# A change to a kernel

A Trainium2 kernel in raw Bass. Each change is traced through the code before it is run; then its result is given, and at the end why.

## The inputs

From the reference program:

~~~python
kernel_name = 'mk_gnn_resnorm_d2_gnn_r8_a703b8'
~~~

The reference program's inputs, by name, type and shape:

~~~text
x: float32 [6250, 160]
src: int32 [200000]
dst: int32 [200000]
edge_attr_16: float32 [200000, 16]
edge_attr_32: float32 [200000, 32]
edge_attr_4: float32 [200000, 4]
node_vec1: float32 [6250, 1]
L0_gnn_W1: float32 [64, 8, 64]
L0_gnn_W2: float32 [32, 8, 64]
L0_gnn_W3: float32 [64, 8, 32]
L0_gnn_W4: float32 [32, 8, 32]
L0_gnn_Wm: float32 [160, 160]
L0_gnn_bm: float32 [160]
L0_gnn_Wu: float32 [320, 160]
L0_gnn_bu: float32 [160]
L1_gnn_Wfc1: float32 [16, 64]
L1_gnn_Wfc2: float32 [64, 192]
L1_gnn_Wsc0: float32 [64, 64]
L1_gnn_Wsc1: float32 [32, 32]
L1_gnn_Wl1_0: float32 [64, 64]
L1_gnn_Wl1_1: float32 [32, 32]
L1_gnn_Wl2_s: float32 [96, 64]
L1_gnn_Wl2_v: float32 [96, 32]
L1_gnn_Wa: float32 [96, 1]
~~~

## The kernel

This version passes the check below. Parts that the changes do not touch are left out, as marked.

~~~python
import concourse.bass as bass
from concourse import mybir
from contextlib import ExitStack
import numpy as np
fp32 = mybir.dt.float32
bf16 = mybir.dt.bfloat16
i32 = mybir.dt.int32
ALU = mybir.AluOpType
ACT = mybir.ActivationFunctionType
AX = mybir.AxisListType
P = 128
N_NODES = 6250
# ... lines 13 to 15 left out
TILES = 1568
# ... lines 17 to 25 left out
VW = 8
EP = 16
EPOCHS = TILES // EP
MASK_PARTS = 4
MASK_TILES = EP // MASK_PARTS
BLOCKS = -(-TILES // P)
SRC_BUCKETS = -(-N_NODES // P)
# ... lines 33 to 40 left out
SPANC = TILES // SPANS
SPAN_PAIRS = SPANC // (2 * EP)
UNITS = SRC_BUCKETS // SPAN_PAIRS
FIRST_UNITS = (UNITS + 1) // 2
QUAD = 4
QUADS = TILES // QUAD
QUAD_EDGES = QUAD * P
# ... lines 48 to 54 left out
        self.name, self.shift, self.by_tile = name, shift, by_tile
# ... lines 56 to 70 left out
def alloc_rank(ctx, nc, g, banks, counts_only, stage="", beside=None):
    R = Rank()
    def sb(n, s, d=fp32):
        return ctx.enter_context(nc.sbuf_tensor(f"{stage}{g.name}_{n}", s, d))
    def sem(n):
        return nc.alloc_semaphore(name=f"{stage}{g.name}_{n}")
# ... lines 77 to 96 left out
        R.count = sb("count", [P, Q, 4, LO])
        R.fresh = sb("fresh", [P, Q, 4, LO])
        R.picked = sb("picked", [P, GROUPS, LO])
        R.pos_f = sb("pos_f", [P, TILES])
# ... lines 101 to 137 left out
        last = nc.vector.tensor_tensor(
            tile[:, par, :, :], R.digits[:, d, bass.ds(step * GROUPS, GROUPS)].unsqueeze(2).broadcast_to([P, GROUPS, size]),
            C["iota"][:, 0:size].unsqueeze(1).broadcast_to([P, GROUPS, size]), ALU.is_equal)
# ... lines 141 to 146 left out
        last = nc.tensor.matmul(R.ps_h[:, q, :, :], hi, lo, start=start and q == 0, stop=stop and q == Q - 1)
    return last
def rank_vector(nc, dve, g, R, C, node, s_node, rounds, counting=True, placing=True):
    done = [0]
    def link(ins):
        done[0] += 1
        ins.then_inc(R.s_dve, 1)
        dve.wait_ge(R.s_dve, done[0])
# ... lines 155 to 193 left out
            last = nc.vector.tensor_tensor(R.count[:, q, :, :], C["own_group"], small[:, 13, :].unsqueeze(1).broadcast_to([P, 4, LO]), ALU.mult)
# ... lines 195 to 199 left out
        first = done[0]
# ... lines 201 to 223 left out
        link(nc.vector.tensor_tensor_reduce(out=R.junk[:, 0:n], in0=R.mask[:, 0:n], in1=values, scale=1.0, scalar=0.0,
                                            op0=ALU.mult, op1=ALU.add, accum_out=out))
# ... lines 226 to 230 left out
            sum_below(R.s_row[:, :], R.ones[:, 0:g.buckets], C["tile_end"][:, c:c + 1], R.tile_last[:, c:c + 1])
# ... lines 232 to 273 left out
        link(nc.vector.tensor_tensor_reduce(out=R.junk[:, :], in0=R.mask[:, :], in1=ones, scale=1.0, scalar=0.0,
                                            op0=ALU.mult, op1=ALU.add, accum_out=R.vtab[:, 0, c:c + 1]))
        link(nc.vector.tensor_tensor_reduce(out=R.junk[:, :], in0=R.mask[:, :], in1=R.ds_row[:, :], scale=1.0, scalar=0.0,
                                            op0=ALU.mult, op1=ALU.add, accum_out=R.vtab[:, 1, c:c + 1]))
# ... lines 278 to 281 left out
def rank_tensor(nc, pe, g, R, C, counting=True, placing=True):
# ... lines 283 to 304 left out
            last = nc.tensor.transpose(R.ps_t[:, q, :], R.onehot_hi[:, par, 4 * q:4 * q + 4, :].rearrange("p g d -> p (g d)"), C["ident16"])
# ... lines 306 to 311 left out
            nc.tensor.matmul(R.ps_eq[:, b, 0:Q, :], C["ident16"], C["not_earlier"], start=True, stop=False)
# ... lines 313 to 338 left out
def rank_scalar(nc, act, g, R, C, D, placing=True):
# ... lines 340 to 384 left out
        "iota": np.tile(np.arange(P, dtype=np.float32), (P, 1)),
        "ident": np.eye(P, dtype=np.float32),
        "not_earlier": np.tile(-(k[:, None] >= k[None, :]).astype(np.float32), (1, Q)),
# ... lines 388 to 403 left out
            out["tile_end"] = (np.arange(P * g.tile_cols, dtype=np.float32) * P + (P - 1)).reshape(P, g.tile_cols)
# ... lines 405 to 407 left out
class Scatter:
    def __init__(self, ctx, nc, s_begun, name, width):
        self.name, self.width = name, width
        self.stage = ctx.enter_context(nc.sbuf_tensor(f"{name}_stage", [P, 2, CHUNK, width], fp32))
        self.place = ctx.enter_context(nc.sbuf_tensor(f"{name}_place", [P, 2, CHUNK], i32))
        self.s_in = [nc.alloc_semaphore(name=f"{name}_in{r}") for r in range(2)]
        self.s_out = [nc.alloc_semaphore(name=f"{name}_out{r}") for r in range(2)]
        self.s_begun = s_begun
        self.s_staged = nc.alloc_semaphore(name=f"{name}_staged")
def load_attributes(engine, S, parts, t, r, size=CHUNK):
# ... lines 418 to 450 left out
def load_rank_constants(nc, ctx, sem, A, ident, ident16, iota, first, stage=""):
    G0, G1 = A["groupings"]
    def sb(n, s, d=fp32):
        return ctx.enter_context(nc.sbuf_tensor(stage + n, s, d))
    iota16 = sb("iota16", [P, LO], bf16)
    if not first:
        not_earlier32 = sb("not_earlier32", [P, Q * P])
        not_earlier = sb("not_earlier", [P, Q * P], bf16)
        tile_end = sb("tile_end", [P, G0.tile_cols])
    if not first:
        own_group = sb("own_group", [P, 4, LO])
    sums = {n: sb(n, [P, P]) for n in (() if first else ("all_groups", "groups_before", "digits_before"))}
    visit_no = {g.name: sb("visit_" + g.name, [P, g.cols]) for g in (() if first else (G0, G1))}
    s_const, s_made = sem(stage + "s_const"), sem(stage + "s_made")
    consts = [] if first else [(own_group, A["own_group"].rearrange("p (g l) -> p g l", l=LO))]
    consts += [(sums[n], A[n]) for n in sums] + [(visit_no[n], A["visit_" + n]) for n in visit_no]
    consts += [(ident, A["ident"]), (iota, A["iota"])] if first else [(not_earlier32, A["not_earlier"]), (tile_end, A["tile_end"])]
    def load(sp):
        for tile, dram in consts:
            sp.dma_start(tile[:], dram).then_inc(s_const, 16)
    def make(dve):
        dve.wait_ge(s_const, 16 * len(consts))
        if first:
            nc.vector.tensor_copy(ident16[:, :], ident[:, :]).then_inc(s_made, 1)
# ... lines 475 to 490 stand in the diff
    VG = 4
# ... lines 492 to 501 left out
    with outer:
        def sb_in(ctx, stage=""):
            return lambda n, s, d=fp32: ctx.enter_context(nc.sbuf_tensor(stage + n, s, d))
        def ps_in(ctx, stage=""):
            return lambda n, s, d=fp32: ctx.enter_context(nc.psum_tensor(stage + n, s, d))
        def sem_in(ctx, stage=""):
            return lambda n: ctx.enter_context(nc.semaphore(stage + n))
        sb = sb_in(outer)
# ... lines 510 to 513 left out
        ident = sb("ident", [P, P])
        ident16 = sb("ident16", [P, P], bf16)
        iota = sb("iota", [P, P])
        out_of_order = sb("out_of_order", [1, 1], i32)
# ... lines 518 to 530 left out
        def edges_out_of_order(engine):
            return engine.value_load(out_of_order[0:1, 0:1], min_val=0, max_val=4 * SLOTS)
        with nc.cleanup_on_exit(), ExitStack() as ctx:
# ... lines 534 to 540 stand in the diff
            bucket = sb("bucket", [P, TILES], bf16)
            next_place = sb("next_place", [P, SRC_BUCKETS])
            base_i = sb("base_i", [1, EPOCHS], i32)
            neg_at = sb("neg_at", [P, TILES + 2 * EP], bf16)
# ... lines 545 to 567 left out
            def load_rows(sp, n, r):
                flat = rel_rows[bass.ds(n * EP, EP), :].rearrange("(o t) e -> o (t e)", o=1)
                sp.dma_start(rel_row[:, r, :], flat.broadcast_to([P, EP * P])).then_inc(s_rows[r], 16)
            def fill(engine, k):
                row = engine.value_load(fill_i[0:1, k:k + 1], min_val=0, max_val=(GROUPS_MAX - 1) * GROUP_ROWS)
                engine.dma_start(msgs[bass.ds(row, GROUP_ROWS), :].rearrange("(p h j) w -> p h (j w)", p=P, h=2),
                                 zeros[:, :].unsqueeze(1).broadcast_to([P, 2, 2 * MSG])).then_inc(s_filled, 16)
            with ExitStack() as pro:
# ... lines 576 to 595 stand in the diff
                before = sb("before", [P, P])
# ... lines 597 to 607 stand in the diff
                group_no = sb("group_no", [P, GROUPS_MAX])
                past = sb("past", [P, GROUPS_MAX])
                end_col = sb("end_col", [SRC_BUCKETS, 1])
                group_f = sb("group_f", [1, 2, GROUPS_MAX])
# ... lines 612 to 638 stand in the diff
                        for tile, dram in ((w_xy[0:64, 0:512], W1), (w_xy[0:64, 512:768], W3), (w_xy[64:96, 0:512], W2), (w_xy[64:96, 512:768], W4),
# ... lines 640 to 656 left out
                    def _(pool):
                        nc.gpsimd.memset(src_t[:, FULL, :], 0).then_inc(s_blank, 1)
                        nc.gpsimd.memset(dst_t[:, FULL, :], 0).then_inc(s_blank, 1)
                        nc.gpsimd.memset(zeros[:, :], 0.0).then_inc(s_made, 16)
                        nc.gpsimd.memset(stage[:, :, :, :], 1.0)
                    @block.vector
                    def _(dve):
                        nc.vector.memset(w_z[NV:2 * NV, :], 0.0)
                        nc.vector.memset(xz[NV:2 * NV, :], 0.0)
                        nc.vector.memset(ones16[:, :], 1.0).then_inc(s_made, 16)
                        nc.vector.memset(one[:, :], 1.0).then_inc(s_made, 16)
# ... lines 668 to 706 stand in the diff
                        nc.vector.tensor_copy(first_q[:, :], first_f[:, :, :].rearrange("o n (a v) -> o (n a) v", v=QUAD)[:, :, 0])
                        nc.vector.tensor_scalar(base_f[:, :], first_f[:, :, 0], float(NODE_ROWS - P), None, ALU.min).then_inc(s_base, 1)
# ... lines 709 to 723 stand in the diff
                            ins.then_inc(s_small, 1)
                            dve.wait_ge(s_small, done[0])
                        dve.wait_ge(s_counted, SRC_BUCKETS)
# ... lines 727 to 736 left out
                        link(nc.vector.tensor_scalar(next_place[:, :], small[:, 6, :], -1.0, None, ALU.add))
                        link(nc.vector.tensor_scalar(small[0:1, 7, :], small[0:1, 5, :], float(GROUP_ROWS), -float(GROUP_ROWS), ALU.mult, ALU.add))
                        nc.vector.tensor_copy(fill_i[:, :], small[0:1, 7, :]).then_inc(s_ends, 1)
# ... lines 740 to 768 stand in the diff
                        nc.vector.tensor_scalar(past[0:SRC_BUCKETS, :], group_no[0:SRC_BUCKETS, :], end_col[:, 0:1], None, ALU.is_ge).then_inc(s_past, 1)
                        nc.vector.tensor_scalar(group_f[0:1, 1, :], group_no[0:1, :], small[0:1, 5, SRC_BUCKETS - 1:SRC_BUCKETS], None, ALU.is_ge).then_inc(s_group, 1)
                        nc.vector.tensor_scalar(small[0:1, 7, 1:2], small[0:1, 5, SRC_BUCKETS - 1:SRC_BUCKETS], -1.0, None, ALU.add).then_inc(s_group, 1)
                        dve.wait_ge(s_group_ps, 1)
                        dve.wait_ge(s_group, 2)
                        nc.vector.tensor_tensor(group_f[0:1, 0, :], ps_n[0:1, 0:GROUPS_MAX], group_f[0:1, 1, :], ALU.add).then_inc(s_group, 1)
# ... lines 775 to 779 left out
                        nc.vector.tensor_scalar(small[0:1, 7, 2:3], small[0:1, 5, SRC_BUCKETS - 1:SRC_BUCKETS], float(GROUP_UNROLL - 1), None, ALU.add).then_inc(s_group, 1)
                        dve.wait_ge(s_group, 7)
                        nc.vector.tensor_copy(small_i[0:1, 0, 0:1], small[0:1, 7, 2:3]).then_inc(s_group, 1)
                        dve.wait_ge(s_group, 8)
# ... lines 784 to 796 stand in the diff
                        act.wait_ge(s_ends, 1)
                        act.wait_ge(s_made, 16 * 9)
                        for k in range(1, SRC_BUCKETS, 2):
                            fill(act, k)
                    @block.tensor
                    def _(pe):
                        def rows_of(tile, b):
                            rows = P if b < FULL else REST
                            return tile[0:rows, b, :], rows
                        pe.wait_ge(s_bucket_t, 1)
                        for b in range(BLOCKS):
                            cols, rows = rows_of(bucket_t, b)
# ... lines 809 to 811 left out
                        for k in range(SRC_BUCKETS):
                            pe.wait_ge(s_in, k + 1)
                            for b in range(BLOCKS):
                                rows = P if b < FULL else REST
# ... lines 816 to 818 left out
                        pe.wait_ge(s_local_t, 1)
                        pe.wait_ge(s_bucket, 1)
                        for b in range(BLOCKS):
# ... lines 822 to 829 stand in the diff
                        pe.wait_ge(s_neg, 1)
                        for c in range(SPANS):
                            if c:
                                pe.wait_ge(s_neg_at, c)
                            nc.tensor.matmul(ps_w[:, 0:SPANC], all_ones[0:1, :], neg_f[:, :, :].rearrange("o n k -> o (n k)")[:, c * SPANC:(c + 1) * SPANC],
                                             start=True, stop=True).then_inc(s_neg_ps, 1)
# ... lines 836 to 839 left out
            with ExitStack() as main:
# ... lines 841 to 847 left out
                eq = sb("eq2", [P, UNITS, SPANC], bf16)
                off = sb("off2", [P, FIRST_UNITS, SPANC], bf16)
                found = sb("found", [P, SPANC])
                place = sb("place", [P, 2, EP], i32)
                ps_y = [ps(f"ps_y{b}", [P, 512]) for b in range(3)]
                ps_m = [ps(f"ps_m{b}", [P, 512]) for b in range(4)]
                ps_at = ps("ps_at", [P, 512])
                s_blank_y = sem("blank_y")
                s_ones, s_eq, s_run, s_took, s_next = (sem(n) for n in ("ones2", "eq2", "run2", "took2", "next2"))
                s_fresh, s_kept, s_off = sem("fresh2"), sem("kept2"), sem("off2")
# ... lines 858 to 874 left out
                limit = spare[1][:, 2048:2048 + 2 * NODES_OUT].rearrange("o (a q) -> o a q", q=NODES_OUT)
# ... lines 876 to 881 stand in the diff
                    return flat.rearrange("p (b e) -> p b e", e=QUAD_EDGES)
# ... lines 883 to 886 left out
                with nc.Block(no_gpsimd_drain=True) as block:
                    @block.sync
# ... lines 889 to 894 stand in the diff
                                load_rows(sp, t * 2 + r, r)
# ... lines 896 to 907 left out
                    def _(pool):
                        for r in range(2):
                            nc.gpsimd.memset(by_node[:, r, :, :], 0.0).then_inc(s_blank_y, 1)
                        def scatter(t, r, first=False, last=False):
                            n = t * 2 + r
                            if not first:
                                pool.wait_ge(s_out[r], t * (16 * EP))
                                pool.sem_inc(s_begun, 1)
# ... lines 916 to 922 stand in the diff
                                pool.wait_ge(s_mev, n * PAIRS0 + (BANKS + g + 1))
# ... lines 924 to 938 left out
                    def _(dve):
# ... lines 940 to 942 left out
                        bits = eq[:, :, :].bitcast(mybir.dt.uint16)
# ... lines 944 to 946 left out
                        def places(t, at, key, fresh, s, lo, hi):
                            def count(i):
                                if i == 0 and at is not None:
                                    dve.wait_ge(s_took, t * UNITS)
                                    dve.wait_ge(s_next, t * UNITS)
                                    dve.wait_ge(s_kept, t)
                                elif i > 1 or (i and at is not None):
                                    dve.wait_ge(s_took, t * UNITS + (i - 1))
                                    dve.wait_ge(s_next, t * UNITS + (i - 1))
                                if i in (0, FIRST_UNITS):
                                    dve.wait_ge(s_eq, t * 2 + (1 if i == 0 else 2))
                                nc.vector.tensor_tensor_scan(ps_run[:, i % 2, :], ps_one.broadcast_to([P, SPANC]), eq[:, i, :],
                                                             next_place[:, bass.ds(key + i, 1)], ALU.mult, ALU.add).then_inc(s_run, 1)
                            def take(i):
                                if i:
                                    dve.wait_ge(s_took, t * UNITS + i)
                                dve.wait_ge(s_run, t * UNITS + (i + 1))
                                dve.sem_inc(s_begun, 1)
                                nc.vector.copy_predicated(found[:, :], bits[:, i, :], ps_run[:, i % 2, :]).then_inc(s_took, 1)
                                nc.vector.tensor_copy(next_place[:, bass.ds(key + i, 1)], ps_run[:, i % 2, SPANC - 1:SPANC]).then_inc(s_next, 1)
# ... lines 967 to 1015 left out
                        def quad_tables():
                            links = [0]
                            def link(ins):
                                links[0] += 1
                                ins.then_inc(s_quad, 1)
                                dve.wait_ge(s_quad, links[0])
                            src_i, dst_i = quads(nat), quads(flipped)
                            src_f, dst_f = (by_node[:, r, :, :].rearrange("p c w -> p (c w)")[:, 0:4 * QUAD_EDGES].rearrange("p (b e) -> p b e", e=QUAD_EDGES) for r in range(2))
                            parts = ((slice(0, P), slice(0, QB)), (slice(0, QR), slice(QB, QB + 1)))
                            dve.wait_ge(s_attr, EPOCHS * 3)
                            dve.wait_ge(s_src_q, 32)
# ... lines 1027 to 1032 stand in the diff
                            link(nc.vector.memset(one_row[:, :], 1.0))
# ... lines 1034 to 1045 left out
                            link(nc.vector.tensor_tensor(wide[:, 2, 0:QUADS - 1], first_q[:, 1:], first_q[:, 0:QUADS - 1], ALU.subtract))
                            link(nc.vector.tensor_scalar(wide[:, 2, QUADS - 1:QUADS], first_q[:, LAST_QUAD:LAST_QUAD + 1], -1.0, float(N_NODES - 1), ALU.mult, ALU.add))
# ... lines 1048 to 1054 stand in the diff
                            nc.vector.tensor_scalar(split_q[:, 0, :], ps_at[:, 0:QUADS], row_no[:, 0:1], None, ALU.is_le)
                            nc.vector.tensor_scalar(split_q[:, 1, :], ps_at[:, 0:QUADS], row_no[:, 0:1], None, ALU.is_gt)
# ... lines 1057 to 1080 left out
                    def _(act):
# ... lines 1082 to 1103 left out
                        def find(t, r, at, key):
# ... lines 1105 to 1174 left out
                    def _(pe):
# ... lines 1176 to 1185 left out
                        XS, XX, XY, XZ = slice(0, 64), slice(64, 96), slice(96, 128), slice(0, 32)
# ... lines 1187 to 1237 left out
                        for r in range(2):
                            epoch(EPOCHS // 2 - 1, r, ahead=False)
# ... lines 1240 to 1245 stand in the diff
                                if c:
# ... lines 1247 to 1257 left out
        REST = 64 + NV + 1
# ... lines 1259 to 1269 left out
        def ranks(ctx, sem):
            sb, ps = sb_in(ctx, "any_"), ps_in(ctx, "any_")
            C, load, make = load_rank_constants(nc, ctx, sem, A, ident, ident16, iota, False, "any_")
            src, dst = (acc_a[:, n * TILES:(n + 1) * TILES].bitcast(i32) for n in range(2))
            s_src, s_dst = sem("s_src"), sem("s_dst")
# ... lines 1275 to 1309 left out
        def buckets(ctx, sem):
# ... lines 1311 to 1328 left out
            rel = sb("rel", [P, 2, VG])
# ... lines 1330 to 1363 left out
            def sync(sp):
# ... lines 1365 to 1374 left out
                XS, XX, XY = slice(0, 64), slice(64, 96), slice(96, 128)
# ... lines 1376 to 1415 left out
                def link(ins):
                    done[0] += 1
                    ins.then_inc(s_dve, 1)
                    dve.wait_ge(s_dve, done[0])
# ... lines 1420 to 1589 left out
                def sem(n):
                    return nc.alloc_semaphore(name=n)
# ... lines 1592 to 1612 left out
                def load(engine, t, u):
                    n = t * GROUP_UNROLL + u
                    row = engine.value_load(group_row[0:1, bass.ds(n, 1)], min_val=0, max_val=(GROUPS_MAX - 1) * GROUP_ROWS)
                    engine.wait_ge(s_sum, n + 1)
                    engine.dma_start(rows_in[:, u % RINGZ, :, :], msgs[bass.ds(row, GROUP_ROWS), :].rearrange("(p j) w -> p j w", p=P)).then_inc(s_in[u % RINGZ], 16)
# ... lines 1618 to 1651 left out
                def _(pool):
                    nc.gpsimd.memset(acc[:, :, :], 0.0).then_inc(s_clear, 1)
                    nc.gpsimd.memset(w_rest[:, :], 0.0).then_inc(s_wzero, 1)
                    nc.gpsimd.memset(wn_a[:, :, :], 0.0).then_inc(s_wzero, 1)
                    nc.gpsimd.memset(wn_b[:, :, :], 0.0).then_inc(s_wzero, 1)
# ... lines 1657 to 1731 left out
            def _(sp):
                with sp.If(edges_out_of_order(sp) > 0):
                    meet(sp, s_meet, 1)
                    ranked.load(sp)
                    meet(sp, s_meet, 2)
                    ranked.sync(sp)
                    meet(sp, s_meet, 3)
                    summed.sync(sp)
            @block.gpsimd
            def _(pool):
                with pool.If(edges_out_of_order(pool) > 0):
                    meet(pool, s_meet, 1)
                    meet(pool, s_meet, 2)
                    ranked.gpsimd(pool)
                    meet(pool, s_meet, 3)
                    summed.gpsimd(pool)
            @block.vector
            def _(dve):
                with dve.If(edges_out_of_order(dve) > 0):
                    meet(dve, s_meet, 1)
                    ranked.make(dve)
                    meet(dve, s_meet, 2)
                    ranked.vector(dve)
                    meet(dve, s_meet, 3)
                    summed.vector(dve)
            @block.scalar
            def _(act):
                with act.If(edges_out_of_order(act) > 0):
                    meet(act, s_meet, 1)
                    meet(act, s_meet, 2)
                    ranked.scalar(act)
                    meet(act, s_meet, 3)
                    summed.scalar(act)
            @block.tensor
            def _(pe):
                with pe.If(edges_out_of_order(pe) > 0):
                    meet(pe, s_meet, 1)
                    meet(pe, s_meet, 2)
                    ranked.tensor(pe)
                    meet(pe, s_meet, 3)
                    summed.tensor(pe)
# ... lines 1773 to 1790 left out
            s_one, s_sum, s_u = (sem(n) for n in ("one", "sum", "u"))
# ... lines 1792 to 1799 left out
                def _(sp):
                    for c, part in enumerate(PARTS):
                        sp.dma_start(xt_a[:, part], A["xT"][0:P, part]).then_inc(s_xt[c], 16)
                        sp.dma_start(rest[0:NV, part], A["xT"][P:D0, part]).then_inc(s_xt[c], 16)
                    for i in range(NODE_TILES):
                        sp.wait_ge(s_fs, i + 1)
                        sp.dma_start(f_tab[cols(i), :], out_fs[:, i % FB, 0, :]).then_inc(s_st[i % FB], 16)
                        sp.wait_ge(s_base1, i + 1)
                        sp.dma_start(base_tab[cols(i), :], out_fs[:, i % FB, 1, :]).then_inc(s_st[i % FB], 16)
                    for b in range(FB):
                        sp.wait_ge(s_st[b], 32 * len(range(b, NODE_TILES, FB)))
# ... lines 1811 to 1934 left out
            rel = sb("rel", [P, 2, BATCH1])
# ... lines 1936 to 1941 left out
            run = sb("run", [P, 2, BATCH1, W1_])
# ... lines 1943 to 1956 left out
            s_run = sem("run")
# ... lines 1958 to 2237 left out
            base = sb("base", [P, 2, D0])
            count = sb("count", [P, 2, 4])
# ... lines 2240 to 2251 left out
            s_last = sem("last")
# ... lines 2253 to 2259 left out
                def load(t, h, first):
                    i = t * AHEAD + h
                    if not first:
                        engine.wait_ge(s_t, i - AHEAD + 1)
                    engine.wait_ge(s_last, 2)
                    for b in (2 * half, 2 * half + 1):
                        row = engine.value_load(last_i[0:1, bass.ds(i * 4 + b, 1)], min_val=0, max_val=G1.visits - 1)
                        engine.dma_start(cur[:, h, b, :], sums_tab[bass.ds(row, 1), :, :].rearrange("o p w -> p (o w)")).then_inc(s_cur[half][h], 16)
# ... lines 2268 to 2450 left out
                base = sb("base", [P, D0])
                made = sb("made", [P, OUT])
# ... lines 2453 to 2481 left out
                s_base, s_out, s_last_base = sem("base"), sem("out"), sem("last_base")
# ... lines 2483 to 2709 left out
                    def take(i, added, full=full):
                        slot = act.value_load(tile_slot[0:1, bass.ds(i, 1)], min_val=0, max_val=SLOTS_E - 4)
                        act.wait_ge(s_add, added)
                        act.sem_inc(s_begun, 1)
                        nc.scalar.copy(full[:, :, :], sums[:, bass.ds(slot, 4), :]).then_inc(s_full, 1)
# ... lines 2715 to 2865 left out
            def _(sp):
                with sp.If(edges_out_of_order(sp) > 0):
                    meet(sp, s_meet, 1)
                    edges.sync(sp)
                    meet(sp, s_meet, 2)
                    nodes.sync(sp)
            @block.gpsimd
            def _(pool):
                with pool.If(edges_out_of_order(pool) > 0):
                    meet(pool, s_meet, 1)
                    edges.gpsimd(pool)
                    meet(pool, s_meet, 2)
                    nodes.gpsimd(pool)
            @block.vector
            def _(dve):
                with dve.If(edges_out_of_order(dve) > 0):
                    meet(dve, s_meet, 1)
                    edges.vector(dve)
                    meet(dve, s_meet, 2)
                    nodes.vector(dve)
            @block.scalar
            def _(act):
                with act.If(edges_out_of_order(act) > 0):
                    meet(act, s_meet, 1)
                    edges.scalar(act)
                    meet(act, s_meet, 2)
                    nodes.scalar(act)
            @block.tensor
            def _(pe):
                with pe.If(edges_out_of_order(pe) > 0):
                    meet(pe, s_meet, 1)
                    edges.tensor(pe)
                    meet(pe, s_meet, 2)
                    nodes.tensor(pe)
# ... lines 2900 to 2910 left out
    def pad(v, rows, value=0):
# ... lines 2912 to 2952 left out
    A, given = {"groupings": (G0, G1)}, {}
# ... lines 2954 to 2956 left out
        A[n] = nc.dram_tensor("in_" + n, v.shape, my.dt.from_np(v.dtype), kind="ExternalInput").ap()
# ... lines 2958 to 2971 left out
~~~

## The check

Each version is built for the chip and then run in the instruction-level simulator with its race detector on. The run must end, and the outputs must be finite and agree with the reference within bounds. A version can fail by a data race, a semaphore race, a deadlock, NaN or inf, wrong values, a read of memory that it has not written, or a refusal by the build. The simulator fills memory that was never written with NaN and refuses most reads of bytes that still belong to an earlier tile.

## Change 1, to the kernel above

~~~diff
--- before.py
+++ after.py
@@ -475,16 +475,8 @@
         else:
             nc.vector.tensor_copy(not_earlier[:, :], not_earlier32[:, :]).then_inc(s_made, 1)
         nc.vector.tensor_copy(iota16[:, :], iota[:, 0:LO]).then_inc(s_made, 1)
-    if first:
-        with nc.Block() as block:
-            @block.sync
-            def _(sp):
-                load(sp)
-            @block.vector
-            def _(dve):
-                make(dve)
     made = {"iota": iota16, "ident16": ident16[:, :], **{n: t[:, :] for n, t in sums.items()}, **{"visit_" + n: t for n, t in visit_no.items()}}
-    return made if first else ({**made, "own_group": own_group[:, :, :], "not_earlier": not_earlier[:, :], "tile_end": tile_end}, load, make)
+    return (made, load, make) if first else ({**made, "own_group": own_group[:, :, :], "not_earlier": not_earlier[:, :], "tile_end": tile_end}, load, make)
 def gnn_kernel(nc, A, out, scratch):
     D0 = 160
     NS, NV = 64, 32
@@ -534,7 +526,7 @@
             sb, ps = sb_in(ctx), ps_in(ctx)
             def sem(n):
                 return nc.alloc_semaphore(name=n)
-            C = load_rank_constants(nc, ctx, sem, A, ident, ident16, iota, True)
+            C, load_constants, make_constants = load_rank_constants(nc, ctx, sem, A, ident, ident16, iota, True)
             rel_row = sb("rel_row", [P, 2, EP * P], mybir.dt.uint8)
             pos_f = sb("pos_f", [P, TILES])
             loc = sb("loc", [P, TILES], bf16)
@@ -576,20 +568,17 @@
                 sb, ps = sb_in(pro), ps_in(pro)
                 FULL, REST = TILES // P, TILES % P
                 COLS = BLOCKS * P
-                dst = sb("dst", [P, TILES], i32)
-                next_dst = sb("next_dst", [P, TILES], i32)
-                falls = sb("falls", [P, TILES])
                 dst_t = sb("dst_t", [P, BLOCKS, P], i32)
                 src_t = sb("src_t", [P, BLOCKS, P], i32)
                 digit_t = sb("digit_t", [P, BLOCKS, P], i32)
                 bucket_t = sb("bucket_t", [P, BLOCKS, P], bf16)
                 local_t = sb("local_t", [P, BLOCKS, P], bf16)
                 in_t = sb("in_t", [P, 3, BLOCKS, P], bf16)
-                rel = sb("rel", [P, BLOCKS, P])
+                rel = sb("rel", [P, BLOCKS, P], mybir.dt.uint8)
                 rel_u8 = sb("rel_u8", [P, BLOCKS, P], mybir.dt.uint8)
                 first = sb("first", [P, BLOCKS])
-                rel_off = sb("rel_off", [P, BLOCKS, P])
-                eq = sb("eq", [P, 4, SPANC], bf16)
+                off = sb("off", [P, UNITS, SPANC], bf16)
+                eq = sb("eq", [P, SRC_BUCKETS, SPANC], bf16)
                 ones16 = sb("ones16", [P, SPANC], bf16)
                 one = sb("one", [P, 1])
                 all_ones = sb("all_ones", [P, P])
@@ -597,11 +586,7 @@
                 first_i = sb("first_i", [1, TILES], i32)
                 first_f = sb("first_f", [1, EPOCHS, EP])
                 neg_f = sb("neg_f", [1, EPOCHS, EP])
-                far = sb("far", [1, EPOCHS, EP])
                 base_f = sb("base_f", [1, EPOCHS])
-                n_far = sb("n_far", [1, 1])
-                n_bad = sb("n_bad", [P, 2])
-                bad = sb("bad", [P, 1])
                 small = sb("small", [P, 8, SRC_BUCKETS])
                 small_i = sb("small_i", [P, 2, SRC_BUCKETS], i32)
                 fill_i = sb("fill_i", [1, SRC_BUCKETS], i32)
@@ -612,27 +597,27 @@
                 ps_x = ps("ps_x", [P, 4, 512])
                 ps_n = ps("ps_n", [P, 512])
                 ps_w = ps("ps_w", [P, 512])
-                s_made, s_blank, s_dst, s_next, s_src_t, s_dst_t, s_first = (sem(n) for n in ("made", "blank", "dst", "next", "src_t", "dst_t", "first"))
+                s_made, s_blank, s_src_t, s_dst_t, s_first = (sem(n) for n in ("made", "blank", "src_t", "dst_t", "first"))
                 s_digit, s_bucket_t, s_local_t, s_in, s_counted = (sem(n) for n in ("digit", "bucket_t", "local_t", "in_t", "counted"))
                 s_bucket_ps, s_local_ps, s_bucket, s_local = (sem(n) for n in ("bucket_ps", "local_ps", "bucket", "local"))
-                s_rel, s_rel_u8, s_bad, s_bad_ps, s_order = (sem(n) for n in ("rel", "rel_u8", "bad", "bad_ps", "order"))
-                s_base, s_neg, s_far, s_neg_ps, s_neg_at = (sem(n) for n in ("base", "neg", "far", "neg_ps", "neg_at"))
+                s_rel, s_rel_u8 = sem("rel"), sem("rel_u8")
+                s_base, s_neg, s_neg_ps, s_neg_at = (sem(n) for n in ("base", "neg", "neg_ps", "neg_at"))
                 s_small, s_sums_ps, s_ends = (sem(n) for n in ("small", "sums_ps", "ends"))
-                s_eq, s_run, s_took, s_pos = (sem(n) for n in ("eq", "run", "took", "pos"))
+                s_off, s_eq, s_run, s_took = (sem(n) for n in ("off", "eq", "run", "took"))
                 s_end_ps, s_end, s_past, s_group_ps, s_group = (sem(n) for n in ("end_ps", "end", "past", "group_ps", "group"))
                 with nc.Block() as block:
                     @block.sync
                     def _(sp):
                         flat_dst, flat_src = (A[n].rearrange("p t -> (p t)") for n in ("dst", "src"))
-                        sp.wait_ge(s_blank, 2)
                         for tile, flat, s in ((src_t, flat_src, s_src_t), (dst_t, flat_dst, s_dst_t)):
                             sp.dma_start(tile[:, 0:FULL, :], flat[0:FULL * P * P].rearrange("(b p e) -> p b e", p=P, e=P)).then_inc(s, 16)
+                            if tile is src_t:
+                                load_constants(sp)
+                                sp.wait_ge(s_blank, 2)
                             sp.dma_start(tile[0:REST, FULL, :], flat[FULL * P * P:].rearrange("(p e) -> p e", e=P)).then_inc(s, 16)
                         sp.dma_start(before[:, :], A["before"]).then_inc(s_made, 16)
                         sp.dma_start(pos_f[:, TILES - PAD_TILES:], A["pad_place"]).then_inc(s_made, 16)
                         sp.dma_start(group_no[:, :], A["group_no"]).then_inc(s_made, 16)
-                        sp.dma_start(dst[:, :], A["dst"]).then_inc(s_dst, 16)
-                        sp.dma_start(next_dst[:, :], A["next_dst"]).then_inc(s_next, 16)
                         sp.dma_start(first_i[:, :], flat_dst.rearrange("(o t e) -> o t e", o=1, e=P)[:, :, 0], allow_slow_non_contiguous=True).then_inc(s_first, 16)
                         load_attributes(sp, 0)
                         W1, W2, W3, W4 = (A[n].rearrange("a b c -> a (b c)") for n in ("W1", "W2", "W3", "W4"))
@@ -668,39 +653,22 @@
                         nc.vector.memset(all_ones[:, :], 1.0).then_inc(s_made, 16)
                         nc.vector.memset(pos_f[:, 0:TILES - PAD_TILES], 0.0).then_inc(s_made, 16)
                         nc.vector.memset(neg_at[:, TILES:], 0.0).then_inc(s_made, 16)
+                        make_constants(dve)
                         dve.wait_ge(s_src_t, 32)
                         nc.vector.tensor_scalar(digit_t[:, :, :], src_t[:, :, :], 7, None, ALU.logical_shift_right).then_inc(s_digit, 1)
                         dve.wait_ge(s_digit, 1)
                         nc.vector.tensor_copy(bucket_t[:, :, :].rearrange("p b (j i) -> p b j i", j=4), digit_t[:, :, :].rearrange("p b (i j) -> p b j i", j=4)).then_inc(s_bucket_t, 1)
                         nc.vector.tensor_scalar(src_t[:, :, :], src_t[:, :, :], P - 1, None, ALU.bitwise_and).then_inc(s_digit, 1)
-                        dve.wait_ge(s_digit, 2)
-                        nc.vector.tensor_copy(local_t[:, :, :].rearrange("p b (j i) -> p b j i", j=4), src_t[:, :, :].rearrange("p b (i j) -> p b j i", j=4)).then_inc(s_local_t, 1)
                         dve.wait_ge(s_bucket_t, 1)
                         for k in range(SRC_BUCKETS):
                             if k >= 3:
                                 dve.wait_ge(s_counted, k - 2)
                             nc.vector.tensor_scalar(in_t[:, k % 3, :, :], bucket_t[:, :, :], float(k), None, ALU.is_equal).then_inc(s_in, 1)
-                        dve.wait_ge(s_dst, 16)
-                        dve.wait_ge(s_next, 16)
-                        nc.vector.tensor_tensor(falls[:, :], dst[:, :], next_dst[:, :], ALU.is_gt).then_inc(s_bad, 1)
                         dve.wait_ge(s_dst_t, 32)
-                        nc.vector.tensor_scalar(rel[:, :, :].rearrange("p b (j i) -> p b j i", j=4), dst_t[:, :, :].rearrange("p b (i j) -> p b j i", j=4),
-                                                float(N_NODES - 1), None, ALU.min).then_inc(s_rel, 1)
+                        nc.vector.tensor_scalar(first[:, :], dst_t[:, :, 0], float(N_NODES - 1), None, ALU.min).then_inc(s_rel, 1)
                         dve.wait_ge(s_rel, 1)
-                        nc.vector.tensor_copy(first[:, :], rel[:, :, 0]).then_inc(s_rel, 1)
-                        dve.wait_ge(s_bad, 1)
-                        nc.vector.tensor_reduce(n_bad[:, 0:1], falls[:, :], AX.X, ALU.add).then_inc(s_bad, 1)
-                        dve.wait_ge(s_rel, 2)
-                        nc.vector.tensor_tensor(rel[:, :, :], rel[:, :, :], first[:, :].unsqueeze(2).broadcast_to([P, BLOCKS, P]), ALU.subtract).then_inc(s_rel, 1)
-                        dve.wait_ge(s_rel, 3)
-                        off = rel_off[:, :, :]
-                        nc.vector.tensor_scalar(off, rel[:, :, :], 0.0, None, ALU.is_lt).then_inc(s_bad, 1)
-                        dve.wait_ge(s_bad, 3)
-                        nc.vector.scalar_tensor_tensor(off, rel[:, :, :], float(VW - 1), off, ALU.is_gt, ALU.add).then_inc(s_bad, 1)
-                        dve.wait_ge(s_bad, 4)
-                        nc.vector.tensor_reduce(n_bad[:, 1:2], off.rearrange("p b e -> p (b e)"), AX.X, ALU.add).then_inc(s_bad, 1)
-                        dve.wait_ge(s_bad, 5)
-                        nc.vector.tensor_tensor(bad[:, :], n_bad[:, 0:1], n_bad[:, 1:2], ALU.add).then_inc(s_bad, 1)
+                        nc.vector.scalar_tensor_tensor(rel[:, :, :], dst_t[:, :, :], float(N_NODES - 1), first[:, :].unsqueeze(2).broadcast_to([P, BLOCKS, P]),
+                                                       ALU.min, ALU.subtract).then_inc(s_rel, 1)
                         dve.wait_ge(s_first, 16)
                         nc.vector.tensor_scalar(first_f[:, :, :].rearrange("o n k -> o (n k)"), first_i[:, :], float(N_NODES - 1), None, ALU.min).then_inc(s_base, 1)
                         dve.wait_ge(s_base, 1)
@@ -709,15 +677,6 @@
                         dve.wait_ge(s_base, 2)
                         nc.vector.tensor_copy(base_i[:, :], base_f[:, :]).then_inc(s_base, 1)
                         nc.vector.tensor_tensor(neg_f[:, :, :], base_f[:, :].unsqueeze(2).broadcast_to([1, EPOCHS, EP]), first_f[:, :, :], ALU.subtract).then_inc(s_neg, 1)
-                        dve.wait_ge(s_neg, 1)
-                        nc.vector.tensor_scalar(far[:, :, :], neg_f[:, :, :], float(VW - P), None, ALU.is_lt).then_inc(s_far, 1)
-                        dve.wait_ge(s_far, 1)
-                        nc.vector.tensor_reduce(n_far[:, :], far[:, :, :].rearrange("o n k -> o (n k)"), AX.X, ALU.add).then_inc(s_far, 1)
-                        dve.wait_ge(s_bucket_ps, 1)
-                        nc.vector.tensor_copy(bucket[:, :], ps_x[:, :, :].rearrange("p a b -> p (a b)")[:, 0:TILES]).then_inc(s_bucket, 1)
-                        dve.wait_ge(s_bad_ps, 1)
-                        dve.wait_ge(s_far, 2)
-                        nc.vector.tensor_tensor(out_of_order[:, :], ps_n[0:1, 511:512], n_far[:, :], ALU.add).then_inc(s_order, 1)
                         done = [0]
                         def link(ins):
                             done[0] += 1
@@ -740,29 +699,24 @@
                         dve.wait_ge(s_made, 16 * 9)
                         dve.wait_ge(s_bucket, 1)
                         dve.wait_ge(s_local, 1)
-                        n = [0]
                         bits = eq[:, :, :].bitcast(mybir.dt.uint16)
-                        last = SRC_BUCKETS
-                        def find(u):
+                        def count(u):
                             if u >= 4:
                                 dve.wait_ge(s_took, 2 * (u - 4) + 2)
-                            nc.vector.tensor_scalar(eq[:, u % 4, :], bucket[:, 0:SPANC], float(u), None, ALU.is_equal).then_inc(s_eq, 1)
-                        def count(u):
-                            dve.wait_ge(s_eq, u + 1)
-                            nc.vector.tensor_tensor_scan(ps_x[:, u % 4, 0:SPANC], ones16[:, :], eq[:, u % 4, :], next_place[:, u:u + 1], ALU.mult, ALU.add).then_inc(s_run, 1)
+                            if u % UNITS == 0:
+                                dve.wait_ge(s_eq, u // UNITS + 1)
+                            nc.vector.tensor_tensor_scan(ps_x[:, u % 4, 0:SPANC], ones16[:, :], eq[:, u, :], next_place[:, u:u + 1], ALU.mult, ALU.add).then_inc(s_run, 1)
                         def take(u):
                             dve.wait_ge(s_run, u + 1)
                             if u:
                                 dve.wait_ge(s_took, 2 * u - 1)
-                            nc.vector.copy_predicated(pos_f[:, 0:SPANC], bits[:, u % 4, :], ps_x[:, u % 4, 0:SPANC]).then_inc(s_took, 1)
+                            nc.vector.copy_predicated(pos_f[:, 0:SPANC], bits[:, u, :], ps_x[:, u % 4, 0:SPANC]).then_inc(s_took, 1)
                             nc.vector.tensor_copy(next_place[:, u:u + 1], ps_x[:, u % 4, SPANC - 1:SPANC]).then_inc(s_took, 1)
-                        for u in range(last + 2):
-                            if u < last:
-                                find(u)
-                            if 1 <= u < last + 1:
-                                count(u - 1)
-                            if u >= 2:
-                                take(u - 2)
+                        for u in range(SRC_BUCKETS + 1):
+                            if u < SRC_BUCKETS:
+                                count(u)
+                            if u:
+                                take(u - 1)
                         dve.wait_ge(s_end_ps, 1)
                         nc.vector.tensor_copy(end_col[:, :], ps_n[0:SRC_BUCKETS, 200:201]).then_inc(s_end, 1)
                         dve.wait_ge(s_end, 1)
@@ -784,13 +738,30 @@
                         nc.vector.tensor_scalar(group_rounds[:, :], small_i[0:1, 0, 0:1], GROUP_UNROLL.bit_length() - 1, None, ALU.logical_shift_right).then_inc(s_group, 1)
                     @block.scalar
                     def _(act):
+                        act.wait_ge(s_bucket_ps, 1)
+                        nc.scalar.copy(bucket[:, :], ps_x[:, :, :].rearrange("p a b -> p (a b)")[:, 0:TILES]).then_inc(s_bucket, 1)
+                        act.wait_ge(s_digit, 2)
+                        nc.scalar.copy(local_t[:, :, :].rearrange("p b (j i) -> p b j i", j=4), src_t[:, :, :].rearrange("p b (i j) -> p b j i", j=4)).then_inc(s_local_t, 1)
+                        act.wait_ge(s_bucket, 1)
+                        def find(c):
+                            if c:
+                                act.wait_ge(s_eq, c)
+                            for u in range(UNITS):
+                                k = c * UNITS + u
+                                nc.scalar.activation(off[:, u, :], bucket[:, 0:SPANC], ACT.Abs, bias=iota[:, k:k + 1], scale=-1.0).then_inc(s_off, 1)
+                            act.wait_ge(s_off, (c + 1) * UNITS)
+                            nc.scalar.activation(eq[:, c * UNITS:(c + 1) * UNITS, :], off[:, :, :], ACT.Relu, bias=1.0, scale=-1.0).then_inc(s_eq, 1)
+                        for c in range(2):
+                            find(c)
                         act.wait_ge(s_local_ps, 1)
                         nc.scalar.copy(loc[:, :], ps_x[:, :, :].rearrange("p a b -> p (a b)")[:, 0:TILES]).then_inc(s_local, 1)
-                        act.wait_ge(s_rel, 3)
-                        nc.scalar.copy(rel_u8[:, :, :], rel[:, :, :]).then_inc(s_rel_u8, 1)
+                        act.wait_ge(s_rel, 2)
+                        nc.scalar.copy(rel_u8[:, :, :].rearrange("p b (j i) -> p b j i", j=4), rel[:, :, :].rearrange("p b (i j) -> p b j i", j=4)).then_inc(s_rel_u8, 1)
                         act.wait_ge(s_rel_u8, 1)
                         act.dma_start(rel_rows[0:FULL * P, :].rearrange("(b p) e -> p b e", p=P), rel_u8[:, 0:FULL, :]).then_inc(s_rows_out, 16)
                         act.dma_start(rel_rows[FULL * P:, :], rel_u8[0:REST, FULL, :]).then_inc(s_rows_out, 16)
+                        for c in range(2, SRC_BUCKETS // UNITS):
+                            find(c)
                         for c in range(SPANS):
                             act.wait_ge(s_neg_ps, c + 1)
                             nc.scalar.copy(neg_at[:, c * SPANC:(c + 1) * SPANC], ps_w[:, 0:SPANC]).then_inc(s_neg_at, 1)
@@ -822,8 +793,6 @@
                             cols, rows = rows_of(local_t, b)
                             last = nc.tensor.matmul(ps_x[:, b // 4, b % 4 * P:b % 4 * P + rows], cols, ident16[0:rows, 0:rows], start=True, stop=True)
                         last.then_inc(s_local_ps, 1)
-                        pe.wait_ge(s_bad, 6)
-                        nc.tensor.matmul(ps_n[0:1, 511:512], bad[:, :], one[:, :], start=True, stop=True).then_inc(s_bad_ps, 1)
                         pe.wait_ge(s_small, 1)
                         nc.tensor.matmul(ps_n[:, 64:64 + SRC_BUCKETS], all_ones[:, :], small[:, 0, :], start=True, stop=True)
                         nc.tensor.matmul(ps_n[:, 64 + SRC_BUCKETS:64 + 2 * SRC_BUCKETS], before[:, :], small[:, 0, :], start=True, stop=True).then_inc(s_sums_ps, 1)
@@ -876,6 +845,10 @@
                 n_wide = spare[1][:, 2560:2564]
                 s_src_q, s_dst_q, s_quad, s_flat_q, s_quad_ps, s_row_ps, s_wide = (sem(n) for n in ("src_q", "dst_q", "quad", "flat_q", "quad_ps", "row_ps", "wide"))
                 s_tabs = sem("tabs")
+                next_q = sb("next_q", [P, QUAD], i32)
+                n_bad = sb("n_bad", [P, 8])
+                ends_q = sb("ends_q", [P, 2, QUAD, QUAD])
+                s_next_q, s_bad_q, s_bad_ps = sem("next_q"), sem("bad_q"), sem("bad_ps")
                 QB, QR = QUADS // P, QUADS % P
                 def quads(tile):
                     flat = tile[:, :, :].rearrange("p a b -> p (a b)").bitcast(i32)
@@ -889,6 +862,9 @@
                     def _(sp):
                         sp.wait_ge(s_flip, 1)
                         load_attributes(sp, 1)
+                        ends = A["next_dst"].rearrange("p t -> (p t)").rearrange("(q e) -> q e", e=QUAD_EDGES)
+                        sp.dma_start(next_q[:, 0:QB], ends[0:QB * P, :].rearrange("(b p) e -> p b e", p=P)[:, :, QUAD_EDGES - 1], allow_slow_non_contiguous=True).then_inc(s_next_q, 16)
+                        sp.dma_start(next_q[0:QR, QB:QB + 1], ends[QB * P:, QUAD_EDGES - 1:]).then_inc(s_next_q, 16)
                         with sp.Fori(1, EPOCHS // 2) as t:
                             for r in range(2):
                                 sp.wait_ge(s_mask, t * 2 + (r - 1))
@@ -916,7 +892,9 @@
                             pool.wait_ge(s_place, n + 1)
                             pool.wait_ge(s_loc, n + 1)
                             for g in range(PAIRS0):
-                                if g == 0:
+                                if first and r == 0:
+                                    pass
+                                elif g == 0:
                                     pool.wait_ge(s_msg, n * PAIRS0 + 2 * PAIRS0)
                                 elif g == HALF0 and not last:
                                     pool.wait_ge(s_msg, n * PAIRS0 + 2 * PAIRS0 + HALF0)
@@ -1027,6 +1005,23 @@
                             for rows, b in parts:
                                 nc.vector.tensor_copy(src_f[rows, b, :], src_i[rows, b, :]).then_inc(s_flat_q, 1)
                             dve.wait_ge(s_dst_q, 32)
+                            dve.wait_ge(s_next_q, 32)
+                            link(nc.vector.memset(n_bad[:, :], 0.0))
+                            link(nc.vector.memset(n_bad[:, 5:6], 1.0))
+                            for c, (rows, b) in enumerate(parts):
+                                last = QUAD_EDGES - 1
+                                link(nc.vector.tensor_tensor(dst_f[rows, b, 0:last], dst_i[rows, b, 0:last], dst_i[rows, b, 1:], ALU.is_gt))
+                                link(nc.vector.tensor_tensor(dst_f[rows, b, last], dst_i[rows, b, last], next_q[rows, b], ALU.is_gt))
+                                link(nc.vector.tensor_reduce(n_bad[rows, c:c + 1], dst_f[rows, b, :], AX.XY, ALU.add))
+                                by_tile = dst_i[rows, b, :].rearrange("p b (v e) -> p b v e", e=P)
+                                for side, e in enumerate((0, P - 1)):
+                                    link(nc.vector.tensor_scalar(ends_q[rows, side, b, :], by_tile[:, :, :, e], float(N_NODES - 1), None, ALU.min))
+                                link(nc.vector.tensor_tensor(ends_q[rows, 0, b, :], ends_q[rows, 1, b, :], ends_q[rows, 0, b, :], ALU.subtract))
+                                link(nc.vector.tensor_scalar(ends_q[rows, 0, b, :], ends_q[rows, 0, b, :], float(VW - 1), None, ALU.is_gt))
+                                link(nc.vector.tensor_reduce(n_bad[rows, 2 + c:3 + c], ends_q[rows, 0, b, :], AX.XY, ALU.add))
+                            nc.vector.tensor_reduce(n_bad[:, 4:5], n_bad[:, 0:4], AX.X, ALU.add).then_inc(s_bad_q, 1)
+                            link(nc.vector.tensor_reduce(n_bad[0:1, 6:7], neg_at[0:1, 0:TILES], AX.X, ALU.min))
+                            link(nc.vector.tensor_scalar(n_bad[0:1, 6:7], n_bad[0:1, 6:7], float(VW - P), None, ALU.is_lt))
                             for rows, b in parts:
                                 link(nc.vector.tensor_scalar(dst_i[rows, b, :], dst_i[rows, b, :], 31, None, ALU.bitwise_and))
                                 nc.vector.tensor_copy(dst_f[rows, b, :], dst_i[rows, b, :]).then_inc(s_flat_q, 1)
@@ -1048,7 +1043,9 @@
                             link(nc.vector.tensor_scalar(wide[:, 2, :], wide[:, 2, :], 31.0, None, ALU.is_gt))
                             link(nc.vector.tensor_reduce(n_wide[:, 2:3], wide[:, 2, :], AX.X, ALU.add))
                             link(nc.vector.tensor_reduce(n_wide[:, 3:4], n_wide[:, 0:3], AX.X, ALU.add))
-                            link(nc.vector.tensor_tensor(out_of_order[:, :], out_of_order[:, :], n_wide[:, 3:4], ALU.add))
+                            link(nc.vector.tensor_tensor(n_wide[:, 3:4], n_wide[:, 3:4], n_bad[0:1, 6:7], ALU.add))
+                            dve.wait_ge(s_bad_ps, 1)
+                            link(nc.vector.tensor_tensor(out_of_order[:, :], ps_at[0:1, 511:512], n_wide[:, 3:4], ALU.add))
                             link(nc.vector.tensor_scalar(n_wide[:, 0:1], out_of_order[:, :], 1.0, float(SLOTS_E), ALU.min, ALU.mult))
                             nc.vector.tensor_scalar(slot_q[:, :, :], node_q[:, 2:4, :], n_wide[:, 0:1], None, ALU.max)
                             dve.wait_ge(s_row_ps, 1)
@@ -1240,6 +1237,9 @@
                         pe.wait_ge(s_mev, EPOCHS * PAIRS0 + BANKS)
                         for c in range(2):
                             flat = by_node[:, c, :, :].rearrange("p c w -> p (c w)")[:, 0:4 * QUAD_EDGES].rearrange("p (b e) -> p b e", e=QUAD_EDGES)
+                            if c:
+                                pe.wait_ge(s_bad_q, 1)
+                                nc.tensor.matmul(ps_at[0:1, 511:512], n_bad[:, 4:5], n_bad[:, 5:6], start=True, stop=True).then_inc(s_bad_ps, 1)
                             for b in range(QB + 1):
                                 rows = P if b < QB else QR
                                 pe.wait_ge(s_flat_q, c * 2 + (1 if b < QB else 2))
~~~

### Trace

1. Hunks in order.
- Constants: the private Block goes; `load` and `make` are returned and run in the prologue (`ident`, `iota`, `ident16`, `iota16`, `s_const`).
- Prologue tiles: `dst`, `next_dst`, `falls`, `rel_off`, `far`, the prologue `n_bad`, `n_far` and `bad` go. `rel` becomes uint8, `off` is new, `eq` grows to 49 slots.
- Semaphores: `dst`, `next`, `bad`, `bad_ps`, `order`, `far`, `pos` leave and `off` arrives. SP order changes.
- Vector: `make_constants`; the order tests go; `rel` comes from one instruction; `find` goes; `count`/`take` index `eq[:, u, :]`.
- Scalar: the `bucket` and `local_t` copies, `find(c)`, and the permutation moved to `rel_u8`.
- Tensor: the `bad` matmul goes.
- Main: `next_q`, `n_bad`, `ends_q`, three semaphores, two DMAs, a skipped Pool wait, order tests in `quad_tables`, and a matmul into `ps_at[0:1, 511:512]`.

2. Constants. With `first`, `consts` holds `ident` and `iota`, so `dve.wait_ge(s_const, 32)` needs both DMAs in full. Does the Tensor engine read `ident16` before it is written? It starts at `pe.wait_ge(s_bucket_t, 1)`. That increment comes from a Vector instruction after `make_constants(dve)`, and a wait on `s_digit` stands between. The Trainium skill's PSUM page calls the Vector queue strict FIFO, and `s_digit` comes from an instruction behind the copy. Scalar reads `iota[:, k:k + 1]` after `s_bucket_ps`, which follows that same chain from `s_const`. Both are ordered.

3. SP. The first `src_t` DMA fills blocks 0 to 11 and the memset fills block 12, so they are disjoint. `sp.wait_ge(s_blank, 2)` precedes both tail DMAs. At `s_blank` SP waits on Pool's opening memsets only, and Vector waits on SP; this wait makes no cycle. The `s_made` count of 9 is before, pos_f tail, group_no, zeros, ones16, one, all_ones, pos_f, neg_at: nine times 16, unchanged.

4. Space in the prologue. TILES is 1568, and TILES/EP gives 98 epochs. The hidden SPANS is consistent with 7: SPANC 224, SPAN_PAIRS 7, UNITS 7. `eq` goes from 1792 to 21952 bytes and `off` adds 3136, so +23296. Removed: 18816 (three TILES tiles), 4992 (`rel`), 6656 (`rel_off`), 6272 (`far`), so over 36700. The prologue shrinks. Main adds 16 + 32 + 128 bytes. Semaphores: 7 leave and 4 arrive.

5. `rel`. Before, it was permuted, then `first = rel[:, :, 0]`, which is element 0 in either order. Now `first` is `min(dst_t[:, :, 0], 6249)`, and `rel = min(dst_t, 6249) - first` unpermuted, in uint8. Scalar's copy applies the same `(i j)` to `(j i)` permutation. `s_rel` is 1 after `first` and 2 after `rel`; Scalar waits 2. Can a value leave the uint8 range? Only when edges fall or span more than 7, and that raises the flag; the old path also converted such values to uint8. The last block past REST is memset to 0, so it is initialised.

6. `ps_x` hand-overs. Tensor writes buckets; Scalar copies after `s_bucket_ps`; Tensor writes locals after `pe.wait_ge(s_local_t, 1)` and `pe.wait_ge(s_bucket, 1)`; Scalar copies `loc` after `s_local_ps`; Vector scans into `ps_x` after `dve.wait_ge(s_local, 1)`. Each bank change of hands has a completion wait. `local_t` reads `src_t` after `s_digit` 2, which is the completed bitwise_and.

7. `find(c)`. c=0: seven Abs writes to `off[:, 0..6]`, then wait `s_off` 7, Relu writes `eq[:, 0:7]`, `s_eq` 1. c=1 waits `s_eq` 1 before rewriting `off`, then `s_off` 14. c=6 waits `s_eq` 6 and `s_off` 49, writing `eq[:, 42:49]`. The value is relu(1 - |k - bucket|): 1 at equality and 0 for an integer distance of 1 or more. bf16 rounding of the distance never brings it under 1. `bucket` is read after `act.wait_ge(s_bucket, 1)`. Column k of `iota` holds k on every partition. The Trainium skill's ScalarE page calls Abs and Relu filler functions present in every table set.

8. `count`/`take`. u=0 waits `s_eq` 1; u=7 waits `s_eq` 2; u=48 is in the group that began with `s_eq` 7. Slot reuse: u=4 waits `s_took` 2, both increments of take 0; u=48 waits 90, the end of take 44. `take(1)` waits `s_took` 1, the earlier predicated copy. Loop trip u=49 only takes 48. No `eq` slot is reused, so Scalar needs no release from Vector.

9. Deadlock? Scalar's wait chain on other engines is bucket_ps, digit 2, local_ps, rel 2, then, after finds 2 to 6, neg_ps, then ends 1 and made 16 * 9. Vector raises `s_rel` 2 before it waits on `s_bucket`, `s_local` or `s_eq`. Its `s_counted` waits need Tensor's counts, which stand before Tensor's wait on `s_local_t`. Later `neg_ps` needs only `s_neg` and `s_neg_at`. No cycle appears in the printed waits.

10. Removed waits. The old `out_of_order` write and its `s_order` are gone; the only printed readers are the later `edges_out_of_order` blocks. Tensor loses `s_bad` 6, but its next write to `ps_n` still waits `s_small` 1.

11. `next_q`. 200704 edges make 392 quads of 512, so QB=3 and QR=8. The DMAs write `[128, 3]` and `[8, 1]`, for 32 on `s_next_q`, and Vector waits 32. Row parts (128, blocks 0-2) and (8, block 3) read exactly those entries. `ends_q[rows, side, b, :]` is `[128,3,4]` or `[8,1,4]`, matching `by_tile[:, :, :, e]`. `n_bad` is zeroed whole, so the untouched rows of columns 1 and 3 are 0. `last - first > 7` equals the old span test once falls are counted separately.

12. Hazards there. Every step is under `link` except the reduction into column 4, which raises `s_bad_q`; the next instructions touch column 6 only. Tensor reads columns 4 and 5 after `s_bad_q` 1. `dst_f` is overwritten only after the linked reduction, and before its `s_flat_q` increment. `neg_at` in bf16 is exact to 256, so the comparison with -120 keeps its meaning.

13. `ps_at[511]`. `split_q` reads 392 columns, which do not reach 511, and `start=True` clears bits, not data. Vector reads it after `s_bad_ps` 1. Could Tensor's row matmul into `ps_at[:, 0:QUADS]` run during that read? That matmul and its wait are in lines left out, as are its operands. If its release stands before the new read, the two engines would meet in one bank, which the Trainium skill's PSUM page names as a collision. The printed lines do not settle this; it remains the main risk. Earlier epoch use of the bank is behind `pe.wait_ge(s_mev, EPOCHS * PAIRS0 + BANKS)`, as far as shown.

14. Cycle with `s_bad_ps`? Tensor reaches it after the c=0 blocks, which need only the source `s_flat_q` increments, raised before the tests; Vector waits on it later. No cycle shows.

15. Pool skip. For n=0 the `s_msg` waits at g=0 and g=HALF0 vanish. Does a scatter then read unfinished data? Each g keeps `pool.wait_ge(s_mev, n * PAIRS0 + (BANKS + g + 1))`, the evacuation it sends, plus `s_place` and `s_loc`. The `s_msg` value lies ahead of the data being sent, so it reads as pacing.

16. Forecast. No printed access fails. The riskiest printed hand-over, `ps_x` and `eq` between Scalar and Vector, is closed by `dve.wait_ge(s_eq, u // UNITS + 1)` and `dve.wait_ge(s_local, 1)`. The open item is a bank conflict on `ps_at`; without evidence for it the version is expected to pass.

Verdict before the run: it passes the check (chance of passing: 71 in 100).

### Result

The version was refused by the build.

~~~text
ValueError: Your last dimension for in_next_dst ap.ap=[[512, 8]] isn't contiguous! This results in O(n) DMAs for 1 element each. Fix or silence with `dma_start(..., allow_slow_non_contiguous=True)` or `with nc.allow_non_contiguous_dma(reason=...)`, which add [1, 1] padding
  line 2966, in kernel: gnn_kernel(nc, A, out, S)
  line 861, in gnn_kernel: @block.sync
  line 867, in _: sp.dma_start(next_q[0:QR, QB:QB + 1], ends[QB * P:, QUAD_EDGES - 1:]).then_inc(s_next_q, 16)
~~~

## Trying a fix

The build refuses the second `next_q` DMA: `ap=[[512, 8]]` is its source, step 512 elements and count 8. TILES 1568 gives 392 quads, so QB is 3, QR is 8, and `ends[QB * P:, QUAD_EDGES - 1:]` is an 8 by 1 slice. Its unit dimension drops out, leaving the 512-element step as the last dimension. Change 1 added the line. The DMA just before it has the same stride but carries `allow_slow_non_contiguous=True`. This repair gives both sources a contiguous last dimension. Fetching the last two elements of each quad does that without silencing the test: `next_q` gains a dimension of 2, and the comparison reads entry 1. The first DMA takes the same form, so its flag goes too.

~~~diff
--- before.py
+++ after.py
@@ -846,5 +846,5 @@
                 s_src_q, s_dst_q, s_quad, s_flat_q, s_quad_ps, s_row_ps, s_wide = (sem(n) for n in ("src_q", "dst_q", "quad", "flat_q", "quad_ps", "row_ps", "wide"))
                 s_tabs = sem("tabs")
-                next_q = sb("next_q", [P, QUAD], i32)
+                next_q = sb("next_q", [P, QUAD, 2], i32)
                 n_bad = sb("n_bad", [P, 8])
                 ends_q = sb("ends_q", [P, 2, QUAD, QUAD])
@@ -864,6 +864,6 @@
                         load_attributes(sp, 1)
                         ends = A["next_dst"].rearrange("p t -> (p t)").rearrange("(q e) -> q e", e=QUAD_EDGES)
-                        sp.dma_start(next_q[:, 0:QB], ends[0:QB * P, :].rearrange("(b p) e -> p b e", p=P)[:, :, QUAD_EDGES - 1], allow_slow_non_contiguous=True).then_inc(s_next_q, 16)
-                        sp.dma_start(next_q[0:QR, QB:QB + 1], ends[QB * P:, QUAD_EDGES - 1:]).then_inc(s_next_q, 16)
+                        sp.dma_start(next_q[:, 0:QB, :], ends[0:QB * P, :].rearrange("(b p) e -> p b e", p=P)[:, :, QUAD_EDGES - 2:]).then_inc(s_next_q, 16)
+                        sp.dma_start(next_q[0:QR, QB, :], ends[QB * P:, QUAD_EDGES - 2:]).then_inc(s_next_q, 16)
                         with sp.Fori(1, EPOCHS // 2) as t:
                             for r in range(2):
@@ -1012,5 +1012,5 @@
                                 last = QUAD_EDGES - 1
                                 link(nc.vector.tensor_tensor(dst_f[rows, b, 0:last], dst_i[rows, b, 0:last], dst_i[rows, b, 1:], ALU.is_gt))
-                                link(nc.vector.tensor_tensor(dst_f[rows, b, last], dst_i[rows, b, last], next_q[rows, b], ALU.is_gt))
+                                link(nc.vector.tensor_tensor(dst_f[rows, b, last], dst_i[rows, b, last], next_q[rows, b, 1], ALU.is_gt))
                                 link(nc.vector.tensor_reduce(n_bad[rows, c:c + 1], dst_f[rows, b, :], AX.XY, ALU.add))
                                 by_tile = dst_i[rows, b, :].rearrange("p b (v e) -> p b v e", e=P)
~~~

Both sources now end in a run of two adjacent elements, so the contiguity test has nothing to refuse. The destinations are 128 by 3 by 2 and 8 by 2, matching their sources, and entry 1 is the old value. `s_next_q` still reaches 32. `next_q` grows by 16 bytes per partition, a small risk in main. The refusal came before any run, so a hidden conflict on `ps_at` or a further build fault may still show; a pass is more likely. Chance of passing: 80 in 100.

The patched version failed with a data race.

~~~text
PsumBankConflict: PSUM bank conflict (core 0): PE WRITE(ps_at) and the earlier DVE READ(ps_at) both use PSUM bank 7, partitions 0-31, and nothing orders them: the earlier instruction is DVE instruction #2493 and engine PE is only synchronized with DVE instructions through #2477. Two engines may not access one 2048-byte PSUM bank within the same 32-partition quadrant at the same time, reads included and whether or not their bytes overlap (here partitions 0-0 on DVE and 0-127 on PE): the bank is one single-ported RAM per partition and the hardware does not arbitrate. On trn2 the NEFF runs to completion and NRT reports TRAINIUM_NC_ERROR_TYPE_PSUM_COLLISION (NRT_EXEC_COMPLETED_WITH_ERR, code 1004), a colliding read can return corrupted data and a colliding Activation or DVE write is mostly dropped; measured for every pairing of a PE write, an Activation read or write and a DVE read or write in one block, clean across quadrants and across banks. Order the two with a semaphore wait, or put them on different banks. (neuron-cc's scheduler fences such pairs, in a pass concourse does not run; 
~~~

### A second try, on top of the first

The first fault is gone: the build passes, and a fault that it hid shows, the one left open by step 13 of the trace. Change 1 makes Vector read `ps_at[0:1, 511:512]` (partitions 0-0) near the end of `quad_tables`. The Tensor write covers partitions 0-127, likely the row matmul into `ps_at[:, 0:QUADS]`, left out here. Tensor is synchronized only through Vector #2477, while the read is #2493, so its release comes before the read; a free column does not separate them within bank 7. One cure is for the read to come before that release. Just after `s_bad_q` the sum needs only the source blocks, and the `s_flat_q` increments of `dst_f` still follow. The message's end is cut.

~~~diff
--- before.py
+++ after.py
@@ -1023,4 +1023,6 @@
                             link(nc.vector.tensor_reduce(n_bad[0:1, 6:7], neg_at[0:1, 0:TILES], AX.X, ALU.min))
                             link(nc.vector.tensor_scalar(n_bad[0:1, 6:7], n_bad[0:1, 6:7], float(VW - P), None, ALU.is_lt))
+                            dve.wait_ge(s_bad_ps, 1)
+                            link(nc.vector.tensor_tensor(n_bad[0:1, 7:8], ps_at[0:1, 511:512], n_bad[0:1, 6:7], ALU.add))
                             for rows, b in parts:
                                 link(nc.vector.tensor_scalar(dst_i[rows, b, :], dst_i[rows, b, :], 31, None, ALU.bitwise_and))
@@ -1044,7 +1046,5 @@
                             link(nc.vector.tensor_reduce(n_wide[:, 2:3], wide[:, 2, :], AX.X, ALU.add))
                             link(nc.vector.tensor_reduce(n_wide[:, 3:4], n_wide[:, 0:3], AX.X, ALU.add))
-                            link(nc.vector.tensor_tensor(n_wide[:, 3:4], n_wide[:, 3:4], n_bad[0:1, 6:7], ALU.add))
-                            dve.wait_ge(s_bad_ps, 1)
-                            link(nc.vector.tensor_tensor(out_of_order[:, :], ps_at[0:1, 511:512], n_wide[:, 3:4], ALU.add))
+                            link(nc.vector.tensor_tensor(out_of_order[:, :], n_bad[0:1, 7:8], n_wide[:, 3:4], ALU.add))
                             link(nc.vector.tensor_scalar(n_wide[:, 0:1], out_of_order[:, :], 1.0, float(SLOTS_E), ALU.min, ALU.mult))
                             nc.vector.tensor_scalar(slot_q[:, :, :], node_q[:, 2:4, :], n_wide[:, 0:1], None, ALU.max)
~~~

Tensor must see `s_flat_q` reach 3 before it goes past the `bad` matmul's group, and that increment now follows the completed, linked read, so every later write to `ps_at` is ordered. Column 7 of `n_bad` is free and Tensor reads only columns 4 and 5. The new risk is a deadlock, if the left-out source blocks need Vector work that comes later; the `if c:` suggests that only the second pass does. A pass is likely. Chance of passing: 80 in 100.

The patched version passed the check.

The run confirms both repairs together; the patched version was not run on a chip. It cures both faults: no run tested the early read alone, but the printed `s_flat_q` waits order it before Tensor's second pass. It gives up an overlap: Vector now waits for the source blocks before masking `dst_i`. The try guessed at left-out lines for the row matmul and the source blocks. The first try's "the same stride" is false: that DMA's last step is 65536 elements.

## Why change 1 failed

The builder's message gives the first rule: in a raw Bass kernel like this one, a DMA's DRAM access pattern may not end in a strided dimension unless the slow form is allowed, on the call or around it. Before the change `next_dst` was loaded whole, in contiguous rows. The second rule, on the Trainium skill's PSUM page, keeps two engines out of one bank and quadrant at once, whichever columns they touch. Before the change the sum lay in `ps_n` and was read in the prologue, away from the later `ps_at` matmuls.

On a chip. The build refuses this version, so no program exists and nothing reaches a chip.

The trace in hindsight. Step 11 went wrong. It found the DMA shapes and the count of 32 on `s_next_q`, and closed there. It assumed that a slice with matching shape is a DMA the builder accepts, and never formed the steps of the tail's source.

Two printed lines gave the clue. The neighbouring `next_q[:, 0:QB]` load passes `allow_slow_non_contiguous=True`, and so does the `first_i` load, which takes one element per row. Keeping the column as a slice, `QUAD_EDGES - 1:`, leaves a dimension of size 1 that hides the stride.

Step 13 asked the right question about `ps_at`, and the first patched run answered it: the conflict was real. Step 16 named it as open and still forecast a pass; its "No printed access fails" is false, since the refused DMA is printed. No printed line ordered the late read before Tensor's next write, and `dve.wait_ge(s_row_ps, 1)`, shortly after the read, hinted that such a write was near.

Two smaller slips did not decide the result. Step 10 missed a printed reader of `out_of_order`: the instruction into `n_wide[:, 0:1]` in `quad_tables`, which the `link` on the write before it orders. Step 9 says that `neg_ps` needs only `s_neg` and `s_neg_at`, but Tensor also passes `pe.wait_ge(s_small, 1)` first; Vector raises `s_small` before it waits on `s_bucket`, `s_local` or `s_eq`, so no cycle follows.

To carry over. For each DMA added, drop the size-1 dimensions and check that the last remaining step on the DRAM side is 1, tail pieces included; where it is not, look for `allow_slow_non_contiguous=True` on that very call, or `nc.allow_non_contiguous_dma` around it. For each PSUM access added, find the waits that keep the other engines' accesses, reads included, off that bank and quadrant before and after it; a free column is no protection.
